# A change to a kernel

A Trainium2 kernel in raw Bass. Each change is traced through the code before it is run; then its result is given, and at the end why.

## The inputs

From the reference program:

~~~python
kernel_name = 'mk_conv_preact_d1_conv_nchw256_20b66c'
_drawn_inputs = setup_inputs
def setup_inputs(seed: int = 0):
    np.random.seed(seed)
    _w = jnp.asarray
    def _rec_inputs():
        import jax
        import jax.numpy as jnp
        _gk = jax.random.key(seed)
        x = -2.928e-05 + 0.1 * jax.random.normal(jax.random.fold_in(_gk, 1), (4, 256, 64, 64), jnp.float32)
        return x
    x = _rec_inputs()
    def _L0_conv_setup():
        import jax, jax.numpy as jnp
        import numpy as np
        B, C, H, W = (4, 256, 64, 64)
        CI = C // 2
        EPS = 1e-05
        key = jax.random.key(seed)
        ks = jax.random.split(key, 3)
        return {'x': jax.random.normal(ks[0], (B, C, H, W), dtype=jnp.float32) * 0.1, 'g_w': jax.random.normal(ks[1], (CI, C), dtype=jnp.float32) * 0.05, 'g_b': jnp.zeros((CI,), dtype=jnp.float32), 'W_w': jax.random.normal(ks[2], (C, CI), dtype=jnp.float32) * 0.05, 'W_b': jnp.zeros((C,), dtype=jnp.float32), 'gamma': jnp.ones((C,), dtype=jnp.float32), 'beta': jnp.zeros((C,), dtype=jnp.float32)}
    _L0_conv_all = _L0_conv_setup()
    _L0_conv_in = {k: v for k, v in _L0_conv_all.items() if k in ('g_w', 'g_b', 'W_w', 'W_b', 'gamma', 'beta', )}
    del _L0_conv_all
    return {
        "x": x,
        "L0_conv_g_w": _L0_conv_in["g_w"],
        "L0_conv_g_b": _L0_conv_in["g_b"],
        "L0_conv_W_w": _L0_conv_in["W_w"],
        "L0_conv_W_b": _L0_conv_in["W_b"],
        "L0_conv_gamma": _L0_conv_in["gamma"],
        "L0_conv_beta": _L0_conv_in["beta"],
    }
def setup_inputs(seed=0):
    import zlib
    import numpy as np
    out = dict(_drawn_inputs(seed))
    spreads = {'L0_conv_g_b': (0.0, 0.1),
     'L0_conv_W_b': (0.0, 0.1),
     'L0_conv_gamma': (1.0, 0.2),
     'L0_conv_beta': (0.0, 0.1)}
    factors = {}
    for name, (base, spread) in spreads.items():
        noise = np.random.default_rng([zlib.crc32(name.encode()), seed]).standard_normal(out[name].shape)
        drawn = base * np.exp(spread * noise) if base else spread * noise
        out[name] = jnp.asarray(drawn.astype(out[name].dtype))
    for name, factor in factors.items():
        out[name] = (out[name] * factor).astype(out[name].dtype)
    return out
~~~

## The kernel

This version passes the check below. Parts that the changes do not touch are left out, as marked.

~~~python
from contextlib import ExitStack
import concourse.bass as bass
from concourse import mybir
F32 = mybir.dt.float32
F32R = mybir.dt.float32r
ALU = mybir.AluOpType
ACT = mybir.ActivationFunctionType
AX = mybir.AxisListType
P = 128
B, C, N = 4, 256, 4096
CI = 128
K = C // P
W = 512
NB = N // W
# ... lines 15 to 25 stand in the diff
def pair(i, j):
    return i * NB - i * (i + 1) // 2 + (j - i - 1)
# ... lines 28 to 42 stand in the diff
def turned_self(j, c):
    return c == j and 0 < j < NB - 1
def plan_tiles(j):
    first = j + 1 if turned_self(j, j) else j
    nr, nl = T * (NB - first), T * j
    if j == NB - 1:
        at = [0.04 * q for q in range(nr)]
    elif j == NB - 2:
        at = [0, 0.9, 0.95, 1]
    else:
        at = [q / (nr - 1) for q in range(nr)]
# ... lines 54 to 58 left out
ORDER = [plan_tiles(j) for j in range(NB)]
def tile(p):
    j, i = divmod(p, TPB)
    c, r = ORDER[j][i]
    return j, c, r, c < j or turned_self(j, c)
LEFT = [p for p in range(TILES) if tile(p)[3]]
NLEFT = len(LEFT)
RIGHT = [p for p in range(TILES) if not tile(p)[3]]
LEFT_NO = {p: w for w, p in enumerate(LEFT)}
RIGHT_NO = {p: n for n, p in enumerate(RIGHT)}
LEFT_OF = {j: [w for w, p in enumerate(LEFT) if p // TPB == j] for j in range(1, NB)}
# ... lines 70 to 78 left out
ADDS_AT = [[w for w in range(NLEFT) if min(LEFT[w] + 1, (LEFT[w] // TPB + 1) * TPB - 1) == p] for p in range(TILES)]
IN_PSUM = [p for p in range(TILES) if not tile(p)[3]]
PSUM_NO = {p: n for n, p in enumerate(IN_PSUM)}
def last_use(u):
    j, c = CHUNKS[u]
    return j * TPB + ORDER[j].index((c, T - 1))
def plan_products():
# ... lines 86 to 92 stand in the diff
        if lack > 0:
            where = sorted(where + [more[q * len(more) // lack] if more else steps[-1] for q in range(lack)])
        made = [0, 0]
        for q in range(n):
            c, t = j + q // T, q % T
            u = CHUNK_NO[j, c]
# ... lines 99 to 104 stand in the diff
PRODUCT_STEP = plan_products()
PRODUCTS_AT = [[x for x in PRODUCTS if PRODUCT_STEP.get(x) == s] for s in range(TILES)]
TAKE_STEP = {x: max(s, min(s + 1, x[0] * TPB - 3)) for x, s in PRODUCT_STEP.items()}
# ... lines 108 to 114 stand in the diff
    for j, c in CHUNKS:
        if turned_self(j, c):
            continue
        merged = MERGE_STEP[j] + 2 if j else 0
        for t in range(T):
            step = j * TPB + ORDER[j].index((c, 0)) - 7 + t
            at[j, c, t] = max(step, min(merged, j * TPB - LAG - 1)) if j else max(step, FIRST_EXP)
    return at
EXP_STEP = plan_exps()
assert all(s < j * TPB - LAG for j, s in MERGE_STEP.items())
EXPS_AT = {s: [x for x in PRODUCTS if EXP_STEP.get(x) == s] for s in range(FIRST_EXP, TILES)}
EXP_NO = {x: n for n, x in enumerate(x for s in range(FIRST_EXP, TILES) for x in EXPS_AT[s])}
NEXP = len(EXP_NO)
# ... lines 128 to 139 stand in the diff
G_AT = {T * (c - 1) - 1: c for c in range(2, NB)}
NEXT_G_AT = {TILES - 16 + 4 * c: c for c in range(2)}
assert all(s > p for s, c in NEXT_G_AT.items() for p in range(TILES) if tile(p)[1] <= c)
SPARE_ROWS = [(h, c) for c in range(NB - 1) for h in range(2)]
SPARE_FROM = {c: max(p for p in SPLIT if tile(p)[1] == c) + 1 for c in range(NB - 1)}
# ... lines 145 to 151 stand in the diff
    held = [None] * NBUFS
    buf, before, step = [], [], []
    for w, p in enumerate(LEFT):
        if turned_self(*tile(p)[:2]):
            buf.append(None)
            before.append(None)
# ... lines 158 to 173 left out
SLOT_USE = [last_use(LAST_IN_SLOT[k]) for k in range(SLOTS)]
SPILLS_AT = {}
for _u, (_j, _c) in enumerate(CHUNKS):
    if _c > _j:
        SPILLS_AT.setdefault(TAKE_STEP.get((_j, _c, T - 1), -1), []).append(_u)
MAXROW_AT = {min(max(ROWS_STEP[j] + 2, LEFT[LEFT_OF[j - 1][-1]] - 1 if j > 1 else 0), LEFT[LEFT_OF[j][0]] - LAG - 1): j
             for j in range(1, NB)}
# ... lines 181 to 191 stand in the diff
    order = []
    for s in list(range(HEAD, TILES)) + list(range(HEAD)):
        jj, i = divmod(s, TPB)
        body = s >= HEAD
        if s in G_AT and (body or more):
            order.append((int(not body), "g", 0, G_AT[s]))
        if more and s in NEXT_G_AT:
# ... lines 199 to 210 stand in the diff
def nonlocal_block(nc, x, wg, bg, ww, vec, out):
    spill = nc.dram_tensor("spill", [PAIRS, P, T, W], F32, kind="Internal").ap()
    yd = nc.dram_tensor("yd", [B, CI, N], F32, kind="Internal").ap()
    xd = x.rearrange("b (k p) n -> b p k n", p=P)
    outd = out.rearrange("b (k p) n -> b p k n", p=P)
    with ExitStack() as ctx:
        def sb(name, shape, dt=F32):
            return ctx.enter_context(nc.sbuf_tensor(name, shape, dt))
        def psum(name, shape):
            return ctx.enter_context(nc.psum_tensor(name, shape, F32))
        def sem(name):
            return ctx.enter_context(nc.semaphore(name))
        with ExitStack() as scope:
            def scoped(name, shape):
                return scope.enter_context(nc.sbuf_tensor(name, shape, F32R))
            xh = scoped("xh", [P, K, N])
            xl = scoped("xl", [P, K, N])
            gh = scoped("gh", [P, NB, T, CI])
            gl = scoped("gl", [P, NB, T, CI])
        fx_a = sb("fx_a", [P, K, N])
        fx_b = sb("fx_b", [P, K, N])
# ... lines 232 to 239 stand in the diff
        wraw = ring[:, 0, 0, 0:K * CI].rearrange("p (k c) -> p k c", k=K)
        colmax = sb("colmax", [P, NB - 1, W])
        gf = sb("gf", [P, NB, T, CI])
        lbuf = sb("lbuf", [P, LBUFS, W])
        phi = sb("phi", [P, HIS, W], F32R)
        plo = sb("plo", [P, LOS, W], F32R)
# ... lines 246 to 254 left out
        bgb = sb("bgb", [P, CI])
        vecs = sb("vecs", [P, 3, K])
        bst = sb("bst", [P, K, NB, 6])
        mv = sb("mv", [P, K, 2])
        gst = sb("gst", [P, 5, K])
        neghalf = sb("neghalf", [P, K])
# ... lines 261 to 268 stand in the diff
        bns = sb("bns", [P, K, B * NB, 6])
        bnmv = sb("bnmv", [P, K, 2])
        bnp = sb("bnp", [P, 4, K])
        shift = sb("shift", [P, B, K])
        bank = psum("bank", [P, 8, W])
        fps = bank[:, 0:2, :]
        pps = bank[:, 2:4, :]
        yps = bank[:, 4:6, :]
        lps = bank[:, 6, :]
        sps = bank[:, 7, :]
        consts_in = sem("consts_in")
        consts_made = sem("consts_made")
# ... lines 281 to 287 stand in the diff
        gn_avg = sem("gn_avg")
        gn_var = sem("gn_var")
        gn_rstd = sem("gn_rstd")
        gnp_made = sem("gnp_made")
        xn_made = sem("xn_made")
        xh_made = sem("xh_made")
        xl_made = sem("xl_made")
# ... lines 295 to 298 left out
        f_made = sem("f_made")
# ... lines 300 to 302 left out
        max_made = sem("max_made")
        rows_made = sem("rows_made")
        maxrow_made = sem("maxrow_made")
        spilled = [sem(f"spilled{k}") for k in range(SLOTS)]
# ... lines 307 to 313 left out
        left_added = sem("left_added")
        tile_used = sem("tile_used")
# ... lines 316 to 329 left out
        fin_x = [sem(f"fin_x{b}") for b in range(B - 1)]
        fin_x_last = [sem(f"fin_x_last{q}") for q in range(FQ)]
        fin_y = [sem(f"fin_y{b}") for b in range(B)]
# ... lines 333 to 335 left out
        fin_out_first = [sem(f"fin_out_first{q}") for q in range(FQ)]
        fin_out = sem("fin_out")
# ... lines 338 to 341 left out
        def left_at(w):
# ... lines 343 to 346 left out
            if k < LBUFS:
                return lbuf[:, k, :]
            h, row = SPARE_ROWS[k - LBUFS]
            return (fy_c, fy_d)[h][:, row * W:(row + 1) * W]
        def whole(p):
# ... lines 352 to 362 stand in the diff
            def load_left(b, w):
                j, i, r, _ = tile(LEFT[w])
                v = LEFT_BEFORE[w]
                if v is not None:
                    sp.wait_ge(left_added, b * NLEFT + v + 1)
                elif LEFT_BUF[w] < LBUFS:
                    sp.wait_ge(spilled[SLOT[CHUNK_NO[i, j]]], spill_count(b, CHUNK_NO[i, j]))
                else:
                    sp.wait_ge(tile_used, b * TILES + LOAD_STEP[w])
                sp.dma_start(left_at(w), spill[pair(i, j), :, r, :]).then_inc(loaded[LEFT_BUF[w]], 16)
            def store_y(b, j):
                sp.wait_ge(y_made, b * NB + j + 1)
                sp.dma_start(yd[bass.ds(b, 1), :, j * W:(j + 1) * W].rearrange("b p w -> p (b w)"), yn[:, :]
                             ).then_inc(y_stored, 16)
# ... lines 377 to 391 stand in the diff
                for u in SPILLS_AT.get(s, []):
                    send(b, u)
                if more and s - 1 in NEXT_PRODUCTS:
                    j, c, t = NEXT_PRODUCTS[s - 1]
# ... lines 396 to 402 left out
                if not more and s in FIN_AT:
                    is_x, n, q = FIN_AT[s]
                    if q == 0:
# ... lines 406 to 419 stand in the diff
            sp.dma_start(vecs[:, :, :], vec).then_inc(consts_in, 16)
            for u in SPILLS_AT[-1]:
                send(0, u)
            for s in range(HEAD):
                step(0, s, True)
            with sp.Fori(0, B - 1) as b:
# ... lines 426 to 432 left out
            sp.wait_ge(tile_used, B * TILES)
            sp.wait_ge(left_added, B * NLEFT)
            for q in range(FQ):
                load_final(False, 2, q)
            sp.wait_ge(y_stored, 16 * B * NB)
            for q in range(FQ):
                load_final(False, 3, q)
# ... lines 440 to 451 stand in the diff
                pool.wait_ge(gn_var, n + 1)
                nc.gpsimd.tensor_tensor(gst[:, 3, :], gst[:, 2, :], neghalf[:, :], ALU.pow).then_inc(gn_rstd, 1)
# ... lines 454 to 460 stand in the diff
                nc.gpsimd.tensor_tensor(gl[:, c, :, :], gf[:, c, :, :], gh[:, c, :, :].bitcast(F32), ALU.subtract).then_inc(gl_made, 1)
            def image(b, more):
# ... lines 463 to 472 stand in the diff
                            make_gl(b + 1, c)
                    j = tile(LEFT[w])[0]
                    if w == LEFT_OF[j][0]:
# ... lines 476 to 498 left out
            for c in NEXT_G_AT.values():
                make_gl(0, c)
            with pool.Fori(0, B - 1) as b:
                image(b, True)
            image(B - 1, False)
            pool.wait_ge(bn_var, 1)
# ... lines 505 to 519 stand in the diff
                        used = max([p for p in range(TILES) if tile(p)[1] == c] + [LEFT[SPARE_LAST[c]]])
                        act.wait_ge(tile_used, (b - 1) * TILES + used + 1)
                        act.wait_ge(left_added, (b - 1) * NLEFT + SPARE_LAST[c] + 1)
                    elif c == len(NEXT_G_AT):
                        act.wait_ge(tile_used, b * TILES)
                        act.wait_ge(left_added, b * NLEFT)
                act.wait_ge(g_added, b * NB + c + 1)
                nc.scalar.copy(gh[:, c, :, :], gf[:, c, :, :]).then_inc(gh_made, 1)
            def exp_right(b, j, c, t):
                u = CHUNK_NO[j, c]
                if t == 0:
                    act.wait_ge(max_made, b * NB + j + 1)
# ... lines 532 to 538 stand in the diff
                if j > 1:
                    act.wait_ge(left_sub, b * NLEFT + LEFT_OF[j][0])
                nc.scalar.copy(maxrow[:, :], sps).then_inc(maxrow_made, 1)
            def exp_left(b, p):
                w = LEFT_NO[p]
                act.wait_ge(left_sub, b * NLEFT + w + 1)
                nc.scalar.activation(left_at(w), left_at(w), ACT.Exp).then_inc(left_exp, 1)
            def split_hi(b, p, first=False):
                if tile(p)[3]:
                    act.wait_ge(left_exp, b * NLEFT + LEFT_NO[p] + 1)
                else:
                    act.wait_ge(turned, b * (TILES - NLEFT) + RIGHT_NO[p] + 1)
                n = SPLIT_NO[p]
                if HI_BEFORE[n] >= 0 or not first:
                    act.wait_ge(tile_used, b * TILES + split_tile(HI_BEFORE[n]) + 1)
                nc.scalar.copy(phi[:, HI_BUF[n], :], whole(p)).then_inc(hi_made, 1)
            def take_inverse(b, j):
# ... lines 556 to 559 left out
                nc.scalar.copy(yn[:, :], lps).then_inc(inverse_taken, 1)
            def step(b, s, more, tail=False, first=False):
# ... lines 562 to 577 left out
                if more and s - TILES in EXPS_AT:
                    for x3 in EXPS_AT[s - TILES]:
                        exp_right(b + 1, *x3)
                if s - 1 in G_AT:
                    make_gh(b, G_AT[s - 1], first)
                if more and s - 1 in NEXT_G_AT:
# ... lines 584 to 595 stand in the diff
                for x3 in EXPS_AT[s]:
                    exp_right(0, *x3)
                if s + LAG >= 0:
                    split_hi(0, s + LAG, first=True)
            for s in range(HEAD):
                step(0, s, True, first=True)
            with act.Fori(0, B - 1) as b:
                for s in range(HEAD, TILES):
                    step(b, s, True)
                for s in range(HEAD):
                    step(b + 1, s, True, tail=True)
            for s in range(HEAD, TILES):
                step(B - 1, s, False)
            take_inverse(B - 1, NB - 1)
# ... lines 610 to 631 stand in the diff
                    dve.wait_ge(counted, n * NB + NB)
                    nc.vector.memset(gst[:, 3, :], 0.0)
                    for k in range(K):
                        last = nc.vector.bn_aggr(mv[:, k, :], bst[:, k, :, :])
                    last.then_inc(gn_in, 1)
                elif stage == 1:
                    dve.wait_ge(gn_avg, n * 2 + 1)
                    nc.vector.tensor_copy(gst[:, 0, :], sps[:, 0:K]).then_inc(gn_own, 1)
                    dve.wait_ge(gn_own, n * 3 + 1)
                    nc.vector.tensor_tensor(gst[:, 1, :], mv[:, :, 0], gst[:, 0, :], ALU.subtract).then_inc(gn_own, 1)
                    dve.wait_ge(gn_own, n * 3 + 2)
                    nc.vector.tensor_tensor(gst[:, 1, :], gst[:, 1, :], gst[:, 1, :], ALU.mult).then_inc(gn_own, 1)
                    dve.wait_ge(gn_own, n * 3 + 3)
                    nc.vector.tensor_tensor(gst[:, 1, :], gst[:, 1, :], mv[:, :, 1], ALU.add).then_inc(gn_in, 1)
                elif stage == 2:
                    dve.wait_ge(gn_avg, n * 2 + 2)
                    nc.vector.tensor_scalar(gst[:, 2, :], sps[:, K:2 * K], GN_EPS, None, ALU.add).then_inc(gn_var, 1)
                else:
                    dve.wait_ge(gn_rstd, n + 1)
                    nc.vector.tensor_tensor(gnp[:, bass.ds(n, 1), 0, :].rearrange("p b k -> p (b k)"), gst[:, 0, :],
                                            gst[:, 3, :], ALU.mult)
                    nc.vector.scalar_tensor_tensor(out=gst[:, 4, :], in0=gst[:, 0, :], scalar=-1.0, in1=gst[:, 3, :],
                                                   op0=ALU.mult, op1=ALU.mult)
                    nc.vector.tensor_scalar(gnp[:, bass.ds(n, 1), 1, :].rearrange("p b k -> p (b k)"), gst[:, 3, :],
                                            1.0, None, ALU.add).then_inc(gnp_made, 1)
            def add_bias(n, c, first=False):
                dve.wait_ge(g_made, n * NB + c + 1)
                nc.vector.tensor_tensor(gf[:, c, :, :], sps.rearrange("p (t c) -> p t c", t=T),
                                        bgb[:, :].unsqueeze(1).broadcast_to([P, T, CI]), ALU.add).then_inc(g_added, 1)
            def take_f(n, j, c, t, before=True):
                s = PRODUCT_NO[j, c, t]
                u = CHUNK_NO[j, c]
                if t == 0:
                    if BEFORE[u] is not None:
# ... lines 666 to 674 stand in the diff
                                               accum_out=rowm[:, t, c:c + 1])
                if c > j:
                    cm = colmax[:, c - 1, :]
                    if j == 0 and t == 0:
                        last = nc.vector.tensor_copy(cm, src)
                    else:
                        if t > 0:
                            dve.wait_ge(f_taken, n * NPROD + s)
# ... lines 683 to 689 stand in the diff
                    nc.vector.tensor_reduce(own_max, rowm[:, :, j:], AX.X, ALU.max).then_inc(max_own, 1)
                    dve.wait_ge(max_own, steps + 1)
                else:
                    nc.vector.tensor_reduce(mx[:, 0, :], rowm[:, :, j:], AX.X, ALU.max)
                    dve.wait_ge(cols_made, n * (NB - 1) + j)
                    nc.vector.tensor_reduce(mx[:, 1, :], sps.rearrange("p (t c) -> p t c", t=T),
                                            AX.X, ALU.max).then_inc(max_own, 1)
# ... lines 697 to 703 stand in the diff
                if n >= LOS or not first:
                    dve.wait_ge(tile_used, b * TILES + split_tile(n - LOS) + 1)
                nc.vector.tensor_tensor(plo[:, n % LOS, :], whole(p), phi[:, HI_BUF[n], :].bitcast(F32),
                                        ALU.subtract).then_inc(lo_made, 1)
            def add_left(b, w):
                dve.wait_ge(left_exp, b * NLEFT + w + 1)
                dve.wait_ge(tile_used, b * TILES + LEFT[w] + 1)
                if w == LEFT_OF[LEFT[w] // TPB][0]:
                    if w > 0:
                        dve.wait_ge(left_summed, b * (NB - 1) + LEFT[w] // TPB - 1)
                    nc.vector.tensor_copy(lacc[:, :], left_at(w)).then_inc(left_added, 1)
                else:
                    dve.wait_ge(left_added, b * NLEFT + w)
                    nc.vector.tensor_tensor(lacc[:, :], left_at(w), lacc[:, :], ALU.add).then_inc(left_added, 1)
            def sum_right(b, j):
                dve.wait_ge(right_exp, b * NEXP + LAST_EXP[j] + 1)
                first = j + 1 if turned_self(j, j) else j
                nc.vector.tensor_reduce(lsum[:, :], rsum[:, j % 2, :, first:], AX.X, ALU.add).then_inc(right_summed, 1)
# ... lines 722 to 729 left out
            def scale(b, j):
                dve.wait_ge(inverse_taken, b * NB + j + 1)
                nc.vector.tensor_tensor(yn[:, :], yps[:, j % 2, :], yn[:, :], ALU.mult).then_inc(y_made, 1)
# ... lines 733 to 736 left out
            def step(b, p, more, tail=False, first=False):
# ... lines 738 to 743 left out
                    add_bias(b, G_AT[p - 1], first)
                if more and p - 1 in NEXT_G_AT:
# ... lines 746 to 757 stand in the diff
                    count_wy(b, j - 1, WY_AT.index(i - 1))
                if tail and i == INVERT_AT + 1:
                    invert(b - 1, NB - 1)
                if tail and i == SCALE_AT + 1:
# ... lines 762 to 769 stand in the diff
                        merge_max(b + 1, 0)
                if i == TPB - 2:
                    sum_right(b, j)
            for i in range(NB):
                count_x(0, i)
# ... lines 775 to 797 left out
            dve.wait_ge(wy_counted, B * K * NB)
            for k in range(K):
                last = nc.vector.bn_aggr(bnmv[:, k, :], bns[:, k, :, :])
            last.then_inc(bn_own, 1)
# ... lines 802 to 808 left out
            nc.vector.tensor_tensor(bnp[:, 3, :], vecs[:, 0, :], bnp[:, 1, :], ALU.mult).then_inc(bn_own, 1)
# ... lines 810 to 814 left out
            for b in range(B):
                last = nc.vector.tensor_tensor(shift[:, b, :], bnp[:, 3, :], gnp[:, b, 0, :], ALU.subtract)
            last.then_inc(bn_ready, 1)
            for f, (b, q) in enumerate(PIECES):
# ... lines 819 to 826 stand in the diff
        @block.tensor
        def _(pe):
            last_image = B - 1
            def average(n, stage, first=False):
                if not first:
                    shared_free(n, "gn", 0, stage)
                pe.wait_ge(gn_in, n * 2 + stage + 1)
                nc.tensor.matmul(sps[:, K * stage:K * (stage + 1)], gavg[:, :], gst[:, 1, :] if stage else mv[:, :, 0],
                                 start=True, stop=True).then_inc(gn_avg, 1)
            def multiply(n, j, c, t, first=False):
                s = PRODUCT_NO[j, c, t]
                if j == 0 and t == 0:
                    pe.wait_ge(xl_made, n * NB + c + 1)
                if s >= 2 or not first:
                    pe.wait_ge(f_taken, n * NPROD + s - 1)
                rows = slice(j * W + t * P, j * W + (t + 1) * P)
                cols = slice(c * W, (c + 1) * W)
                dst = fps[:, s % 2, :]
                for k in range(K):
                    nc.tensor.matmul(dst, xh[:, k, rows], xh[:, k, cols], start=(k == 0), stop=False)
                    nc.tensor.matmul(dst, xh[:, k, rows], xl[:, k, cols], start=False, stop=False)
                    last = nc.tensor.matmul(dst, xl[:, k, rows], xh[:, k, cols], start=False, stop=(k == K - 1))
                last.then_inc(f_made, 1)
            def make_g(b, c, first=False):
# ... lines 851 to 854 left out
                for r in range(T):
                    rows = slice(c * W + r * P, c * W + (r + 1) * P)
                    dst = sps[:, r * CI:(r + 1) * CI]
                    for k in range(K):
                        nc.tensor.matmul(dst, xh[:, k, rows], wgh[:, k, :], start=(k == 0), stop=False)
                        nc.tensor.matmul(dst, xh[:, k, rows], wgl[:, k, :], start=False, stop=False)
                        last = nc.tensor.matmul(dst, xl[:, k, rows], wgh[:, k, :], start=False, stop=(k == K - 1))
                last.then_inc(g_made, 1)
            def turn(b, p, first=False):
# ... lines 864 to 873 left out
                for t in range(T):
                    last = nc.tensor.transpose(pps[:, n % 2, t * P:(t + 1) * P],
                                               ring[:, k, t, r * P:(r + 1) * P], ident[:, :])
                last.then_inc(turned, 1)
            def attend(b, p, first=False):
# ... lines 879 to 885 left out
                else:
                    pe.wait_ge(left_exp, b * NLEFT + LEFT_NO[p] + 1)
# ... lines 888 to 890 left out
                if p not in SPLIT_NO:
                    nc.tensor.matmul(y, gf[:, c, r, :], left_at(LEFT_NO[p]), start=begin, stop=end).then_inc(tile_used, 1)
# ... lines 893 to 897 left out
                nc.tensor.matmul(y, gh[:, c, r, :], lo, start=False, stop=end).then_inc(tile_used, 1)
            def shared_free(n, kind, j, h=0):
                order = SHARED[not isinstance(n, int)]
                at = next(q for q, use in enumerate(order) if use[1:] == (kind, j, h))
# ... lines 902 to 906 left out
                elif kind == "cols":
                    pe.wait_ge(max_made, n * NB + j + 1)
# ... lines 909 to 916 left out
            def turn_cols(b, j):
                shared_free(b, "cols", j)
                pe.wait_ge(f_taken, b * NPROD + PRODUCT_NO[j - 1, j, T - 1] + 1)
                for t in range(T):
                    last = nc.tensor.transpose(sps[:, t * P:(t + 1) * P], colmax[:, j - 1, t * P:(t + 1) * P],
                                               ident[:, :])
# ... lines 923 to 930 stand in the diff
                pe.wait_ge(left_added, b * NLEFT + LEFT_OF[j][-1] + 1)
                pe.wait_ge(inverse_taken, b * NB + j)
                for t in range(T):
                    last = nc.tensor.matmul(lps[:, 2 * t:2 * t + 2], lacc[:, t * P:(t + 1) * P], ones[:, :],
                                            start=True, stop=True)
                last.then_inc(left_summed, 1)
            def spread_inverse(b, j):
                pe.wait_ge(inverted, b * NB + j + 1)
                for t in range(T):
                    last = nc.tensor.transpose(lps[:, t * P:(t + 1) * P], linv[:, t:t + 1].broadcast_to([P, P]),
                                               ident[:, :])
                last.then_inc(inverse_spread, 1)
# ... lines 943 to 947 left out
            def step(b, p, more, tail=False, first=False):
# ... lines 949 to 968 left out
                if more and p in NEXT_G_AT:
                    make_g(b + 1, NEXT_G_AT[p])
                if j >= 1 and i in WY_AT:
# ... lines 972 to 983 stand in the diff
            for x3 in PRODUCTS[:T * NB]:
                multiply(0, *x3, first=True)
            pe.wait_ge(wg_lo, 1)
            for c in NEXT_G_AT.values():
# ... lines 988 to 1003 left out
            for f, (b, q) in enumerate(PIECES):
                if f == 0:
                    pe.wait_ge(wy_counted, B * K * NB)
                if f >= 2:
                    pe.wait_ge(fin_added, f - 1)
                if q == 0:
                    pe.wait_ge(fin_y[b], 16 * FQ)
                for k in range(K):
                    for h in range(FW // W):
                        last = nc.tensor.matmul(bank[:, 4 * (f % 2) + 2 * k + h, :], wwt[:, k * P:(k + 1) * P],
                                                fy[b][:, q * FW + h * W:q * FW + (h + 1) * W], start=True, stop=True)
                last.then_inc(fin_wy, 1)
# ... lines 1016 to 1035 left out
~~~

## The check

Each version is built for the chip and then run in the instruction-level simulator with its race detector on. The run must end, and the outputs must be finite and agree with the reference within bounds. A version can fail by a data race, a semaphore race, a deadlock, NaN or inf, wrong values, a read of memory that it has not written, or a refusal by the build. The simulator fills memory that was never written with NaN and refuses most reads of bytes that still belong to an earlier tile.

## Change 1, to the kernel above

~~~diff
--- before.py
+++ after.py
@@ -15,11 +15,11 @@
 T = W // P
 TPB = NB * T
 TILES = NB * TPB
-X_CUTS = 2
 GROUP = 8
 GN_EPS, BN_EPS = 1e-5, 1e-5
-SLOTS = 8
-LBUFS = 5
+SLOTS = 9
+X_SLOT = 4
+LBUFS = 1
 HIS, LOS = 3, 2
 LAG = 2
 HEAD = 12
@@ -28,15 +28,16 @@
 PAIRS = NB * (NB - 1) // 2
 CHUNKS = [(j, c) for j in range(NB) for c in range(j, NB)]
 CHUNK_NO = {jc: u for u, jc in enumerate(CHUNKS)}
-SLOT = [0, 1, 2, 3, 4, 5, 6, 7,
-        0, 1, 2, 3, 4, 5, 6,
-        7, 0, 1, 2, 3, 4,
-        5, 6, 7, 0, 1,
-        2, 3, 4, 5,
-        6, 7, 1,
-        3, 2,
-        3]
+SLOT = [0, 1, 4, 5, 6, 7, 2, 3,
+        8, 0, 1, 4, 5, 6, 7,
+        2, 3, 8, 0, 1, 4,
+        5, 6, 7, 2, 3,
+        4, 5, 6, 7,
+        8, 0, 1,
+        2, 3,
+        8]
 BEFORE = {u: max((v for v in range(u) if SLOT[v] == SLOT[u]), default=None) for u in range(len(CHUNKS))}
+PRODUCTS_FROM = {j: (j - 1) * TPB for j in range(1, NB)} | {6: 5 * TPB - 8, 7: 5 * TPB + 8}
 PRODUCTS = [(j, c, t) for j, c in CHUNKS for t in range(T)]
 PRODUCT_NO = {jct: s for s, jct in enumerate(PRODUCTS)}
 NPROD = len(PRODUCTS)
@@ -86,7 +87,7 @@
     at = {}
     for j in range(1, NB):
         n = T * (NB - j)
-        steps = range((j - 1) * TPB, (j - 1) * TPB + 25)
+        steps = range(PRODUCTS_FROM[j], PRODUCTS_FROM[j] + (25 if j < 6 else 2 * n))
         where = [s for s in steps if not tile(s)[3]]
         more = [s for s in steps if tile(s)[3]]
         lack = n - len(where)
@@ -99,6 +100,8 @@
             step = where[q * len(where) // n]
             if BEFORE[u] is not None:
                 step = max(step, last_use(BEFORE[u]) + 1 + (t // 2 if j == 1 else t))
+            if j == NB - 1:
+                step = max(step, max(s for x, s in at.items() if x[0] == j - 1) + 3)
             at[j, c, t] = min(max(step, made[-1], made[-2] + 1), j * TPB - 1)
             made.append(at[j, c, t])
     return at
@@ -108,7 +111,10 @@
 TAKES_AT = [[x for x in PRODUCTS if TAKE_STEP.get(x) == s] for s in range(TILES)]
 COLS_STEP = {j: max(TAKE_STEP[x] for x in PRODUCTS if x[0] == j) for j in range(1, NB)}
 MERGE_STEP = {j: COLS_STEP[j] + (1 if j > 1 else 0) for j in range(1, NB)}
-ROWS_STEP = {j: MERGE_STEP[j] + 1 for j in range(1, NB)}
+ROWS_STEP = {j: max(MERGE_STEP[j] + 1, LEFT[LEFT_OF[j - 1][-1]] - 5 if j > 5 else 0) for j in range(1, NB)}
+COLS_OF = {s: j for j, s in COLS_STEP.items()}
+MERGE_OF = {s: j for j, s in MERGE_STEP.items()}
+ROWS_OF = {s: j for j, s in ROWS_STEP.items()}
 FIRST_EXP = -5
 def plan_exps():
     at = {}
@@ -128,12 +134,17 @@
 LAST_EXP = {j: max(EXP_NO[x] for x in EXP_NO if x[0] == j) for j in range(NB)}
 SPILLS = {k: [u for u, (j, c) in enumerate(CHUNKS) if c > j and SLOT[u] == k] for k in range(SLOTS)}
 LAST_IN_SLOT = {k: max(u for u in range(len(CHUNKS)) if SLOT[u] == k) for k in range(SLOTS)}
-X_AT = (NB - 2) * TPB
-STATS_AT = X_AT + 8
-GROUP_AT = STATS_AT + NB
-XN_AT = GROUP_AT + 4
-NEXT_AT = XN_AT + 4
-NEXT_PRODUCTS = {NEXT_AT + q: x for q, x in enumerate(PRODUCTS[:T * NB])}
+X_STEP = [last_use(LAST_IN_SLOT[X_SLOT + c // 2]) + 1 + c % 2 for c in range(NB)]
+STATS_STEP = [max(X_STEP[c] + 6, X_STEP[-1] + c - 4) for c in range(NB)]
+GROUP_AT = STATS_STEP[-1] + 2
+AVERAGE_AT = {GROUP_AT + 1: 0, GROUP_AT + 3: 1}
+GROUP_STAGE = {GROUP_AT: 0, GROUP_AT + 2: 1, GROUP_AT + 4: 2, GROUP_AT + 5: 3}
+XN_STEP = [GROUP_AT + 7 + 4 * c for c in range(NB)]
+XN_OF = {s: c for c, s in enumerate(XN_STEP)}
+STATS_OF = {s: c for c, s in enumerate(STATS_STEP)}
+NEXT_AT, NEXT_TO = XN_STEP[0] + 5, TILES - 11
+NEXT_PRODUCTS = {NEXT_AT + q * (NEXT_TO - NEXT_AT) // (T * NB - 1): x for q, x in enumerate(PRODUCTS[:T * NB])}
+assert XN_STEP[0] > max(PRODUCT_STEP.values()) + 1 and len(NEXT_PRODUCTS) == T * NB and len(STATS_OF) == NB
 assert max(NEXT_PRODUCTS) + 1 < TILES + FIRST_EXP
 INVERT_AT, TAKE_AT, SCALE_AT, WY_AT = 0, 1, 2, (5, 9)
 LATE = [1] * NB
@@ -145,7 +156,6 @@
 SPARE_TO = {c: min([s for s, own in NEXT_G_AT.items() if own == c], default=TILES + 2) for c in range(NB - 1)}
 NBUFS = LBUFS + len(SPARE_ROWS)
 LEAD = 12
-assert all(s > LEFT[LEFT_OF[NB - 3][-1]] for s in (X_AT,)) and not tile(X_AT)[3]
 def plan_buffers():
     free = [0] * LBUFS + [SPARE_FROM[c] for _, c in SPARE_ROWS]
     until = [TILES + 2] * LBUFS + [SPARE_TO[c] for _, c in SPARE_ROWS]
@@ -181,11 +191,12 @@
 AHEAD = {s: min(w for w, p in enumerate(LEFT) if p > s + 6) for s in range(GROUP_AT + 2, max(NEXT_G_AT) + 1)}
 FQ = 4
 FW = N // FQ
+FC = FW // W
 PIECES = [(b, q) for b in range(B) for q in range(FQ)]
-FIN_AT = {X_AT + 2 + 3 * q: (True, 2, q) for q in range(FQ)}
+FIN_AT = {X_STEP[-1] + 2 + 3 * q: (True, 2, q) for q in range(FQ)}
 LAST_PRODUCT = max(max(PRODUCT_STEP.values()), SLOT_USE[0], SLOT_USE[1])
 FIN_ORDER = [(True, q // FQ, q % FQ) for q in range(2 * FQ)] + [(False, q // FQ, q % FQ) for q in range(2 * FQ)]
-FIN_AT |= {LAST_PRODUCT + 2 + 5 * n // 2: piece for n, piece in enumerate(FIN_ORDER)}
+FIN_AT |= {LAST_PRODUCT + 2 + 3 * n: piece for n, piece in enumerate(FIN_ORDER)}
 assert min(s for s, piece in FIN_AT.items() if piece[:2] == (False, 1)) > max(SLOT_USE[2], SLOT_USE[3]) + 1
 assert max(FIN_AT) < TILES
 def plan_shared(more):
@@ -199,12 +210,12 @@
             order.append((1, "g", 0, NEXT_G_AT[s]))
         if i in WY_AT:
             order.append((0, "wy", jj - 1 if body else NB - 1, WY_AT.index(i)))
-        if body and jj + 1 < NB and s == COLS_STEP[jj + 1]:
-            order.append((0, "cols", jj + 1, 0))
-        if body and jj + 1 < NB and s == ROWS_STEP[jj + 1]:
-            order.append((0, "rows", jj + 1, 0))
-        if more and s - GROUP_AT in (0, 1):
-            order.append((1, "gn", 0, s - GROUP_AT))
+        if body and s in COLS_OF:
+            order.append((0, "cols", COLS_OF[s], 0))
+        if body and s in ROWS_OF:
+            order.append((0, "rows", ROWS_OF[s], 0))
+        if more and s in AVERAGE_AT:
+            order.append((1, "gn", 0, AVERAGE_AT[s]))
     return order
 SHARED = {more: plan_shared(more) for more in (False, True)}
 LAST_HEAD_G = max(c for s, c in G_AT.items() if s < HEAD)
@@ -232,8 +243,13 @@
         fy_c = sb("fy_c", [P, N])
         fy_d = sb("fy_d", [P, N])
         ring = sb("ring", [P, SLOTS, T, W])
-        xraw = ring[:, SLOTS // 2:, :, :].rearrange("p s t w -> p (s t w)").rearrange("p (k n) -> p k n", k=K)
-        fx = [fx_a, fx_b, xraw, fx_a]
+        xs = ring[:, X_SLOT:X_SLOT + 4, :, :].rearrange("p s t w -> p (s t) w")
+        def xraw(c):
+            return xs[:, K * c:K * (c + 1), :]
+        def fx(b, k, q):
+            if b == 2:
+                return xs[:, K * FC * q + k:K * FC * (q + 1):K, :]
+            return (fx_a, fx_b, None, fx_a)[b][:, k, q * FW:(q + 1) * FW].rearrange("p (a w) -> p a w", w=W)
         fy = [ring[:, 0:2, :, :].rearrange("p s t w -> p (s t w)"),
               ring[:, 2:4, :, :].rearrange("p s t w -> p (s t w)"),
               fy_c, fy_d]
@@ -261,8 +277,8 @@
         gnp = sb("gnp", [P, B, 2, K])
         rowm = sb("rowm", [P, T, NB])
         mx = sb("mx", [P, 2, T])
-        rmax = sb("rmax", [P, 2, T])
-        nmax = sb("nmax", [P, 2, T])
+        rmax = sb("rmax", [P, 3, T])
+        nmax = sb("nmax", [P, 3, T])
         rsum = sb("rsum", [P, 2, T, NB])
         lsum = sb("lsum", [P, T])
         linv = sb("linv", [P, T])
@@ -281,7 +297,7 @@
         zeroed = sem("zeroed")
         wg_hi = sem("wg_hi")
         wg_lo = sem("wg_lo")
-        x_in = [sem(f"x_in{q}") for q in range(K * X_CUTS)]
+        x_in = [sem(f"x_in{c}") for c in range(NB)]
         counted = sem("counted")
         gn_own = sem("gn_own")
         gn_in = sem("gn_in")
@@ -352,11 +368,10 @@
             return pps[:, PSUM_NO[p] % 2, :] if p in PSUM_NO else left_at(LEFT_NO[p])
         @block.sync
         def _(sp):
-            def load_x(n, q):
-                k, cut = divmod(q, X_CUTS)
-                cols = slice(cut * (N // X_CUTS), (cut + 1) * (N // X_CUTS))
-                sp.dma_start(xraw[:, k, cols], xd[bass.ds(n, 1), :, k, cols].rearrange("b p n -> p (b n)")
-                             ).then_inc(x_in[q], 16)
+            def load_x(n, c):
+                cols = slice(c * W, (c + 1) * W)
+                sp.dma_start(xraw(c), xd[bass.ds(n, 1), :, :, cols].rearrange("b p k n -> p (b k) n")
+                             ).then_inc(x_in[c], 16)
             def send(n, u):
                 sp.wait_ge(f_taken, n * NPROD + PRODUCT_NO[(*CHUNKS[u], T - 1)] + 1)
                 sp.dma_start(spill[pair(*CHUNKS[u])], ring[:, SLOT[u], :, :]).then_inc(spilled[SLOT[u]], 16)
@@ -377,15 +392,19 @@
             def load_final(is_x, b, q):
                 cols = slice(q * FW, (q + 1) * FW)
                 if is_x:
-                    sp.dma_start(fx[b][:, :, cols], xd[b, :, :, cols]
-                                 ).then_inc(fin_x[b] if b < B - 1 else fin_x_last[q], 16)
+                    for k in range(K):
+                        sp.dma_start(fx(b, k, q), xd[b, :, k, cols].rearrange("p (a w) -> p a w", w=W)
+                                     ).then_inc(fin_x[b] if b < B - 1 else fin_x_last[q], 16)
                 else:
                     sp.dma_start(fy[b][:, cols], yd[b, :, cols]).then_inc(fin_y[b], 16)
             def step(b, s, more, tail=False):
-                if more and s == X_AT:
-                    sp.wait_ge(tile_used, b * TILES + X_AT + 1)
-                    for q in range(K * X_CUTS):
-                        load_x(b + 1, q)
+                for c in range(NB):
+                    if more and X_STEP[c] == s:
+                        if c < 2:
+                            sp.wait_ge(left_added, b * NLEFT + LEFT_NO[SLOT_USE[X_SLOT]] + 1)
+                        else:
+                            sp.wait_ge(tile_used, b * TILES + s)
+                        load_x(b + 1, c)
                 for w in range(NLEFT):
                     if LOAD_STEP[w] == s:
                         load_left(b, w)
@@ -406,14 +425,14 @@
                         use = {(True, 2): SLOT_USE[4:8], (False, 0): SLOT_USE[0:2], (False, 1): SLOT_USE[2:4]}
                         if (is_x, n) in use:
                             sp.wait_ge(tile_used, b * TILES + max(use[is_x, n]) + 1)
-                            sp.wait_ge(left_added, b * NLEFT + LEFT_OF[NB - 3 if is_x else NB - 2][-1] + 1)
+                            sp.wait_ge(left_added, b * NLEFT + LEFT_OF[NB - 4 if is_x else NB - 2][-1] + 1)
                         if is_x and n == 0:
                             sp.wait_ge(f_made, B * NPROD)
                         if not is_x and n == 0:
                             sp.wait_ge(y_stored, (B - 1) * (16 * NB))
                     load_final(is_x, n, q)
-            for q in range(K * X_CUTS):
-                load_x(0, q)
+            for c in range(NB):
+                load_x(0, c)
             sp.dma_start(wraw, wg.rearrange("(k p) c -> p k c", p=P)).then_inc(consts_in, 16)
             sp.dma_start(wwt[:, :], ww).then_inc(consts_in, 16)
             sp.dma_start(bgb[:, :], bg.partition_broadcast(P)).then_inc(consts_in, 16)
@@ -440,12 +459,13 @@
             for f, (b, q) in enumerate(PIECES):
                 cols = slice(q * FW, (q + 1) * FW)
                 sp.wait_ge(fin_added, f + 1)
-                sp.dma_start(outd[b, :, :, cols], fx[b][:, :, cols]
-                             ).then_inc(fin_out if b > 0 else fin_out_first[q], 16)
+                for k in range(K):
+                    sp.dma_start(outd[b, :, k, cols].rearrange("p (a w) -> p a w", w=W), fx(b, k, q)
+                                 ).then_inc(fin_out if b > 0 else fin_out_first[q], 16)
                 if b == 1:
-                    sp.wait_ge(fin_out_first[q], 16)
+                    sp.wait_ge(fin_out_first[q], 16 * K)
                     load_final(True, B - 1, q)
-            sp.wait_ge(fin_out, 16 * (B - 1) * FQ)
+            sp.wait_ge(fin_out, 16 * K * (B - 1) * FQ)
         @block.gpsimd
         def _(pool):
             def rstd(n):
@@ -454,7 +474,7 @@
             def make_xl(n, c):
                 cols = slice(c * W, (c + 1) * W)
                 pool.wait_ge(xh_made, n * NB + c + 1)
-                nc.gpsimd.tensor_tensor(xl[:, :, cols], xraw[:, :, cols], xh[:, :, cols].bitcast(F32),
+                nc.gpsimd.tensor_tensor(xl[:, :, cols], xraw(c), xh[:, :, cols].bitcast(F32),
                                         ALU.subtract).then_inc(xl_made, 1)
             def make_gl(b, c):
                 pool.wait_ge(gh_made, b * NB + c + 1)
@@ -463,10 +483,10 @@
                 for c in range(len(NEXT_G_AT), NB):
                     make_gl(b, c)
                 for w in range(NLEFT):
-                    if more and w == AHEAD[GROUP_AT + 2]:
+                    if more and w == AHEAD[GROUP_AT + 4]:
                         rstd(b + 1)
                     for c in range(NB):
-                        if more and w == AHEAD[XN_AT + c]:
+                        if more and w == AHEAD[XN_STEP[c]]:
                             make_xl(b + 1, c)
                     for s, c in NEXT_G_AT.items():
                         if more and w == AHEAD[s]:
@@ -505,15 +525,17 @@
             nc.gpsimd.tensor_tensor(bnp[:, 0, :], bnp[:, 0, :], neghalf[:, :], ALU.pow).then_inc(bn_rstd, 1)
         @block.scalar
         def _(act):
-            def make_xh(n, c):
+            def make_xh(n, c, first=False):
                 cols = slice(c * W, (c + 1) * W)
                 act.wait_ge(gnp_made, n + 1)
                 for k in range(K):
-                    last = nc.scalar.activation(xraw[:, k, cols], xraw[:, k, cols], ACT.Identity,
+                    last = nc.scalar.activation(xraw(c)[:, k, :], xraw(c)[:, k, :], ACT.Identity,
                                                 scale=gst[:, 3, k:k + 1], bias=gst[:, 4, k:k + 1])
                 last.then_inc(xn_made, 1)
                 act.wait_ge(xn_made, n * NB + c + 1)
-                nc.scalar.copy(xh[:, :, cols], xraw[:, :, cols]).then_inc(xh_made, 1)
+                if c == 0 and not first:
+                    act.wait_ge(f_made, n * NPROD)
+                nc.scalar.copy(xh[:, :, cols], xraw(c)).then_inc(xh_made, 1)
             def make_gh(b, c, first=False):
                 if not first:
                     if c in SPARE_LAST:
@@ -532,7 +554,7 @@
                     if c > j:
                         act.wait_ge(spilled[SLOT[u]], spill_count(b, u))
                 nc.scalar.activation(ring[:, SLOT[u], t, :], ring[:, SLOT[u], t, :], ACT.Exp,
-                                     bias=nmax[:, j % 2, t:t + 1], accum_out=rsum[:, j % 2, t, c:c + 1]
+                                     bias=nmax[:, j % 3, t:t + 1], accum_out=rsum[:, j % 2, t, c:c + 1]
                                      ).then_inc(right_exp, 1)
             def take_maxrow(b, j):
                 act.wait_ge(rows_made, b * (NB - 1) + j)
@@ -584,12 +606,12 @@
                     make_gh(b + 1, NEXT_G_AT[s - 1])
                 if j >= 1 and i == TAKE_AT + LATE[j - 1]:
                     take_inverse(b, j - 1)
-                if more and 0 <= s - XN_AT < NB:
-                    make_xh(b + 1, s - XN_AT)
+                if more and s in XN_OF:
+                    make_xh(b + 1, XN_OF[s])
             act.wait_ge(consts_in, 16 * 4)
             nc.scalar.copy(wgh[:, :, :], wraw).then_inc(wg_hi, 1)
             for c in range(NB):
-                make_xh(0, c)
+                make_xh(0, c, first=True)
             for c in NEXT_G_AT.values():
                 make_gh(0, c, first=True)
             for s in range(FIRST_EXP, 0):
@@ -610,22 +632,20 @@
             act.wait_ge(bn_ready, 1)
             for f, (b, q) in enumerate(PIECES):
                 if b == B - 1:
-                    act.wait_ge(fin_x_last[q], 16)
+                    act.wait_ge(fin_x_last[q], 16 * K)
                 elif q == 0:
-                    act.wait_ge(fin_x[b], 16 * FQ)
+                    act.wait_ge(fin_x[b], 16 * K * FQ)
                 for k in range(K):
-                    px = fx[b][:, k, q * FW:(q + 1) * FW]
+                    px = fx(b, k, q)
                     last = nc.scalar.activation(px, px, ACT.Identity,
                                                 scale=gnp[:, b, 1, k:k + 1], bias=shift[:, b, k:k + 1])
                 last.then_inc(fin_scaled, 1)
         @block.vector
         def _(dve):
-            def count_x(n, i):
-                k, c = divmod(2 * i, NB)
-                if c % (NB // X_CUTS) == 0:
-                    dve.wait_ge(x_in[k * X_CUTS + c // (NB // X_CUTS)], n * 16 + 16)
-                for cc in (c, c + 1):
-                    last = nc.vector.bn_stats(bst[:, k, cc, :], xraw[:, k, cc * W:(cc + 1) * W])
+            def count_x(n, c):
+                dve.wait_ge(x_in[c], n * 16 + 16)
+                for k in range(K):
+                    last = nc.vector.bn_stats(bst[:, k, c, :], xraw(c)[:, k, :])
                 last.then_inc(counted, 1)
             def group(n, stage):
                 if stage == 0:
@@ -666,9 +686,9 @@
                         dve.wait_ge(tile_used, n * TILES + last_use(BEFORE[u]) + 1)
                     else:
                         if before:
-                            dve.wait_ge(tile_used, n * TILES + SLOT_USE[u] + 1 - TILES)
-                        if u >= SLOTS // 2:
-                            dve.wait_ge(xl_made, n * NB + NB)
+                            dve.wait_ge(tile_used, n * TILES + SLOT_USE[SLOT[u]] + 1 - TILES)
+                        if 0 <= SLOT[u] - X_SLOT < 4:
+                            dve.wait_ge(xl_made, n * NB + 2 * (SLOT[u] - X_SLOT) + 2)
                 dve.wait_ge(f_made, n * NPROD + s + 1)
                 src = fps[:, s % 2, :]
                 last = nc.vector.tensor_scalar(ring[:, SLOT[u], t, :], src, 1.0, None, ALU.mult, ALU.max,
@@ -683,7 +703,7 @@
                         last = nc.vector.tensor_tensor(cm, src, cm, ALU.max)
                 last.then_inc(f_taken, 1)
             def merge_max(n, j):
-                own_max = rmax[:, j % 2, :]
+                own_max = rmax[:, j % 3, :]
                 steps = n * (2 * NB - 1)
                 dve.wait_ge(f_taken, n * NPROD + PRODUCT_NO[j, NB - 1, T - 1] + 1)
                 if j == 0:
@@ -697,7 +717,7 @@
                     dve.wait_ge(max_own, steps + 2 * j)
                     nc.vector.tensor_tensor(own_max, mx[:, 0, :], mx[:, 1, :], ALU.max).then_inc(max_own, 1)
                     dve.wait_ge(max_own, steps + 2 * j + 1)
-                nc.vector.tensor_scalar(nmax[:, j % 2, :], own_max, -1.0, None, ALU.mult).then_inc(max_made, 1)
+                nc.vector.tensor_scalar(nmax[:, j % 3, :], own_max, -1.0, None, ALU.mult).then_inc(max_made, 1)
             def split_lo(b, p, first=False):
                 n = SPLIT_NO[p]
                 dve.wait_ge(hi_made, b * NSPLIT + n + 1)
@@ -746,12 +766,12 @@
                     add_bias(b + 1, NEXT_G_AT[p - 1])
                 if j >= 1 and i == INVERT_AT + LATE[j - 1]:
                     invert(b, j - 1)
-                if more and 0 <= p - GROUP_AT < 4:
-                    group(b + 1, p - GROUP_AT)
+                if more and p in GROUP_STAGE:
+                    group(b + 1, GROUP_STAGE[p])
                 for x3 in TAKES_AT[p]:
-                    take_f(b, *x3)
-                if j + 1 < NB and p == MERGE_STEP[j + 1]:
-                    merge_max(b, j + 1)
+                    take_f(b, *x3, before=not first)
+                if p in MERGE_OF:
+                    merge_max(b, MERGE_OF[p])
                 if j >= 1 and i == SCALE_AT + LATE[j - 1]:
                     scale(b, j - 1)
                 if j >= 1 and i - 1 in WY_AT:
@@ -762,8 +782,8 @@
                     scale(b - 1, NB - 1)
                 if tail and i - 1 in WY_AT:
                     count_wy(b - 1, NB - 1, WY_AT.index(i - 1))
-                if more and 0 <= p - STATS_AT < NB:
-                    count_x(b + 1, p - STATS_AT)
+                if more and p in STATS_OF:
+                    count_x(b + 1, STATS_OF[p])
                 if more and p - 1 in NEXT_PRODUCTS:
                     take_f(b + 1, *NEXT_PRODUCTS[p - 1])
                     if p - 1 == max(NEXT_PRODUCTS):
@@ -819,8 +839,8 @@
                 dve.wait_ge(fin_scaled, f + 1)
                 dve.wait_ge(fin_wy, f + 1)
                 for k in range(K):
-                    px = fx[b][:, k, q * FW:(q + 1) * FW]
-                    wy = bank[:, 4 * (f % 2) + 2 * k:4 * (f % 2) + 2 * k + 2, :].rearrange("p a w -> p (a w)")
+                    px = fx(b, k, q)
+                    wy = bank[:, 4 * (f % 2) + 2 * k:4 * (f % 2) + 2 * k + 2, :]
                     last = nc.vector.scalar_tensor_tensor(out=px, in0=wy, scalar=bnp[:, 1, k:k + 1], in1=px,
                                                           op0=ALU.mult, op1=ALU.add)
                 last.then_inc(fin_added, 1)
@@ -923,8 +943,9 @@
                 last.then_inc(cols_made, 1)
             def spread_rows(b, j):
                 shared_free(b, "rows", j)
+                pe.wait_ge(max_made, b * NB + j + 1)
                 for t in range(T):
-                    last = nc.tensor.transpose(sps[:, t * P:(t + 1) * P], rmax[:, j % 2, t:t + 1].broadcast_to([P, P]),
+                    last = nc.tensor.transpose(sps[:, t * P:(t + 1) * P], rmax[:, j % 3, t:t + 1].broadcast_to([P, P]),
                                                ident[:, :])
                 last.then_inc(rows_made, 1)
             def sum_left(b, j):
@@ -972,12 +993,12 @@
                     project(b, j - 1, WY_AT.index(i))
                 if tail and i in WY_AT:
                     project(b - 1, NB - 1, WY_AT.index(i))
-                if j + 1 < NB and p == COLS_STEP[j + 1]:
-                    turn_cols(b, j + 1)
-                if j + 1 < NB and p == ROWS_STEP[j + 1]:
-                    spread_rows(b, j + 1)
-                if more and p - GROUP_AT in (0, 1):
-                    average(b + 1, p - GROUP_AT)
+                if p in COLS_OF:
+                    turn_cols(b, COLS_OF[p])
+                if p in ROWS_OF:
+                    spread_rows(b, ROWS_OF[p])
+                if more and p in AVERAGE_AT:
+                    average(b + 1, AVERAGE_AT[p])
             pe.wait_ge(consts_made, 1)
             for stage in range(2):
                 average(0, stage, first=True)
~~~

### Trace

1. Hunks in order.
   - Constants: SLOTS 9, X_SLOT 4, LBUFS 1.
   - New SLOT table, PRODUCTS_FROM, later ROWS_STEP, and the COLS_OF, MERGE_OF and ROWS_OF maps.
   - The next image's x is loaded in eight column pieces into ring slots 4 to 7 (X_STEP, STATS_STEP, GROUP_STAGE, AVERAGE_AT, XN_STEP, NEXT_PRODUCTS).
   - FIN_AT spacing 3; sps order; `xraw(c)` and `fx(b,k,q)` views.
   - rmax and nmax have three rows; x_in has eight semaphores.
   - load_x, load_final, final output counts, pool AHEAD keys, make_xh wait, count_x, take_f waits, spread_rows wait.

2. Space. The ring grows by 8 KiB (4·512·4 bytes) and lbuf shrinks by 4·2 KiB, so these cancel. rmax and nmax add 16 bytes each. By these sizes the growth is 32 bytes.

3. Views. `xs[:, K*c:K*(c+1), :]` puts x chunk c, half k, at row 2c+k. `fx(2,k,q)` takes rows 4q+k to 4q+4 in steps of 2, that is 2(2q+a)+k for a = 0, 1: the same layout. For q=3 the rows are 12+k and 14+k, inside 16. The bank slice `[P, 2, 512]` has the same shape as px. In load_x, `(b k)` has b of size 1 with stride 2·128·N, twice the k stride, so it folds.

4. Slot life. Slots 4 to 7 are last held by (4,4) to (4,7); rows 5 to 7 use 8,0,1 / 2,3 / 8. Could x land on (4,4) while its left tiles are still read? (4,4) is turned_self, and add_left reads it after the attend. For c<2, load_x waits for left_added past `LEFT_NO[SLOT_USE[X_SLOT]]`, and add_left itself waits for tile_used. For slots 5 to 7, `tile_used >= s` with s = last_use+1+c%2 covers the last attend, which follows turn and exp; exp follows spilled for (4,5) to (4,7). Closed.

5. Next image. Row 0 uses 0,1,4,5,6,7,2,3. take_f into slot 4 waits xl_made n·8+2, slot 7 waits n·8+8: exactly the chunks each slot held. Slots 0 to 3 wait on `SLOT_USE[SLOT[u]]`. Slot 8's first chunk is (1,1), with no BEFORE, taken in the head; `before=not first` now gives it the wait on (7,7) for later images and skips it in image 0. Closed.

6. xh overwrite. `act.wait_ge(f_made, n * NPROD)` at c=0 holds the new xh until all old products finish. Old make_g matmuls precede those on PE, and matmuls complete in order, as the Trainium skill on TensorE states. make_xl follows xh_made. Closed.

7. Counts. count_x increments counted once per chunk, 8 per image, as group 0 expects. x_in gets one 16 per image. load_final for x and the output stores issue K DMAs per piece: fin_x 16·2·4, fin_x_last 32, fin_out_first 32, fin_out 16·2·3·4. All waits were changed to match. Each partial stage waits for its full total.

8. rmax and nmax modulo 3. Rows 5, 6 and 7 use 2, 0 and 1, so the early merges of 6 and 7 leave row 5 alone. Row 3's nmax[0] and row 4's nmax[1] were freed by sum_right, which waits right_exp before these merges. Next-image j=0 rewrites nmax[0] after sum_right of row 6. spread_rows now waits max_made for its rmax. Closed.

9. Schedule numbers. Rights in row 4 are spread at q/11, so (4,7,3) sits near step 159 and X_STEP[7] near 161. Then STATS ends near 167, GROUP_AT is near 169, XN_STEP[0] near 176 and NEXT_AT near 181. Row 7's products come from steps 168 to 175; the last product in that range is near 173, and the assertion needs max+1 < XN_STEP[0]. It holds if (5,5) stands early in row 5; lines 54 to 58, which order it, are left out. FIN_AT: LAST_PRODUCT near 191 gives 193+45 = 238 < 256, and (False,1) starts near 229, past row 6.

10. sps order. PE issues cols, rows, average after the g and wy uses, as plan_shared lists them. Averages follow DVE stages 0 and 1 by one step, and rstd belongs to AHEAD[GROUP_AT+4], where stage 2's gn_var comes. The waits in shared_free for gn are left out. No cycle appears: each wait names work of an earlier or the same step.

11. rowm. It has one copy, `rowm[:, t, c:c+1]`, written by take_f and read whole from column j by merge_max. Can row 6's takes precede row 5's merge? Row 5's products lie in 128 to 152, row 6's start at 152. With M row 5's last product step, its take is at M+1 and merge at M+2; takes run before merges within a step. The range 152 to 167 needs 8 steps and holds about 5 or 6 rights, so `more[0]` or the first right makes the first row-6 product 152, taken at 153. Safety needs M ≤ 150. Right q=8 of row 4 stands near 150 to 152, depending on the interleaving in lines 54 to 58, which are left out.

12. Effect if M is 151 or 152. merge_max(5) would read a rowm column written by (6,6,0), while its wait reaches only (5,7,3). The Trainium skill on VectorE says program order alone does not make a same-engine read-after-write safe, so that would be an unguarded read. In value it only shifts a softmax maximum used consistently on both sides. Row 7 has the explicit `+ 3` against this same hazard; row 6 rests on the constant `5 * TPB - 8`.

13. Left buffers. With LBUFS 1, row 1's four loads need lbuf and spare rows; plan_buffers recomputes them from SPARE_FROM. Its body is left out, but column 0's spare rows open early in row 0 if its split tiles end there. load_left's three waits are unchanged.

14. Weighing. The slot table, counts, x hand-over and maxima all close on printed lines. The riskiest access is row 6's first write to rowm against row 5's merge; the line that sets it is `6: 5 * TPB - 8`, and it closes only if row 5 ends by step 150, which no printed line settles. If it fails, the forecast would be a data race. The change carries matching guards elsewhere, so passing is slightly the likelier forecast.

Verdict before the run: it passes the check (chance of passing: 57 in 100).

### Result

The version deadlocked.

~~~text
DeadlockException: Deadlock detected!
simulate(): machine quiescent with 12 timeline(s) still parked — deadlock:
  Core 0: DVE waits for PE, PE waits for DVE.
  The program has branches, so an instruction said to be still to come may never run.
  Core 0: DVE is stuck at I-7296 (RegisterAlu, just before kernel.py:694): tile_used (Sem165) is 191 and must be >= 192. PE I-10350 (Matmult, kernel.py:918) adds 1 on each pass of its loop, and PE is stuck in that loop at I-13117; 499 more instructions would add to it.
  Core 0: PE is stuck at I-13117 (Matmult, kernel.py:916): lo_made (Sem163) is 111 and must be >= 112. DVE I-5029 (TensorTensor, kernel.py:726) adds 1 on each pass of its loop, and DVE is stuck in that loop at I-7296; 227 more instructions would add to it.
  Core 0: SP is stuck at I-554 (DMACopy, kernel.py:387): left_added (Sem164) is 79 and must be >= 80. DVE I-5362 (TensorCopy, kernel.py:734) adds 1 on each pass of its loop, and DVE is stuck in that loop at I-7296; 271 more instructions would add to it.
  Core 0: PL is stuck at I-1544 (TensorTensor, kernel.py:477): xh_made (Sem121) is 13 and must be >= 14. AC
~~~

## Trying a fix

DVE needs tile_used 192 and sees 191; PE needs lo_made 112 to attend tile 191, and DVE, which makes it, is stuck. In `take_f` for the next image, `n * TILES + SLOT_USE[SLOT[u]] + 1 - TILES` gives 192 for slot 1, last held by (5,7), whose last right tile likely stands at 191. By the likely row orders X_STEP ends at 161, STATS_STEP at 167, GROUP_AT is 169 and NEXT_AT is 181. Product 4, chunk (0,1), is then made at 181 + 4*64//31 = 189 and taken at 190, before DVE splits tile 191. The change's `NEXT_AT` line allows that. A repair can place this take after step 191. Starting at slot 1's last use keeps the table and guards. Slots 2 and 3 end by 223 and are first retaken after step 230. The message is cut after the Pool line.

~~~diff
--- before.py
+++ after.py
@@ -143,5 +143,5 @@
 XN_OF = {s: c for c, s in enumerate(XN_STEP)}
 STATS_OF = {s: c for c, s in enumerate(STATS_STEP)}
-NEXT_AT, NEXT_TO = XN_STEP[0] + 5, TILES - 11
+NEXT_AT, NEXT_TO = max(XN_STEP[0] + 5, last_use(LAST_IN_SLOT[SLOT[1]])), TILES - 11
 NEXT_PRODUCTS = {NEXT_AT + q * (NEXT_TO - NEXT_AT) // (T * NB - 1): x for q, x in enumerate(PRODUCTS[:T * NB])}
 assert XN_STEP[0] > max(PRODUCT_STEP.values()) + 1 and len(NEXT_PRODUCTS) == T * NB and len(STATS_OF) == NB
~~~

NEXT_AT becomes 191, so (0,1,0) is made at 197 and taken at 198, after tile 191 is split and attended. The 32 products still have distinct steps, since 54/31 exceeds 1, and still end at 245, below the limit of 251. Slot 2 is first retaken at 233. Memory and semaphore counts stay as they were. The remaining risk is a later fault in the hand-over between images or in the last image, which this deadlock hid. Chance of passing: 77 in 100.

The patched version passed the check.

The run confirms that the hand-over between images now ends without a deadlock or a reported race; the patched version was not run on a chip. The patch cures the fault by moving the order. It gives up ten steps of early start: chunk (0,0), whose slot 0 was not the one named, also moves from 181 to 191. A floor per chunk on `NEXT_PRODUCTS`, like the `last_use(BEFORE[u]) + 1` in `plan_products`, is another place. The row orders behind 191 rest on left-out lines, as "likely" says. The step at which DVE calls `split_lo` for tile 191 is not printed either; that it comes after the blocked take is read from the message, where `lo_made` is one short.

## Why change 1 failed

The deciding rule, from the code and the message, is that a wait on DVE must not need a later DVE instruction. Before the change, (5,7) also held slot 1 last, but X_AT was 192, GROUP_AT 208 and `NEXT_AT` 216, so every next-image take came after row 5 had been split. The change moved the start forward and gave its own lower bound only from XN_STEP, not from the slots. A chip would hang on the same unsatisfiable waits (not run).

The trace in hindsight. Step 5 went wrong. It quoted "Slots 0 to 3 wait on `SLOT_USE[SLOT[u]]`" and closed, treating the presence of the wait as enough; it never asked whether the awaited attend comes before the take in DVE's order. Step 10 then claimed "each wait names work of an earlier or the same step", which is false: a take at step 190 names tile 191. Step 14 repeated the error when it said that the slot table closes on printed lines.

Step 9 already held two of the numbers: NEXT_AT near 181 and LAST_PRODUCT near 191, which includes SLOT_USE[1]. The step of product q = 4 and the holder of slot 1 in row 5 of the SLOT table were the two look-ups left to make.

Steps 11 and 12 suspected a rowm hazard at row 6. The patched version keeps those rowm and PRODUCTS_FROM lines, and its run reported no fault there; the chip is not settled by that.

To carry over. When a change remaps slots or moves next-image work earlier, compute for each first write the step at which its engine waits and the last use it waits for. Check that this last use does not need a later instruction of the waiting engine.
